# A change to a kernel

A Trainium2 kernel in raw Bass. Each change is traced through the code before it is run; then its result is given, and at the end why.

## The inputs

From the reference program:

~~~python
kernel_name = 'mk_gnn_preln_d4_gnn_r8_81ebe8'
~~~

The reference program's inputs, by name, type and shape:

~~~text
x: float32 [12500, 64]
src: int32 [212500]
dst: int32 [212500]
edge_attr_64: float32 [212500, 64]
edge_weight: float32 [212500]
L0_gnn_weight: float32 [16, 64]
L0_gnn_gamma: float32 [64]
L0_gnn_beta: float32 [64]
L1_gnn_weight: float32 [64, 64]
L1_gnn_bias: float32 [64]
L2_gnn_W1: float32 [64, 64]
L2_gnn_b1: float32 [64]
L2_gnn_W2: float32 [64, 64]
L2_gnn_b2: float32 [64]
L3_gnn_u: float32 [16, 64]
L3_gnn_W1a: float32 [128, 64]
L3_gnn_g1a: float32 [64]
L3_gnn_b1a: float32 [64]
L3_gnn_W1b: float32 [64, 64]
L3_gnn_g1b: float32 [64]
L3_gnn_b1b: float32 [64]
L3_gnn_W2a: float32 [192, 64]
L3_gnn_g2a: float32 [64]
L3_gnn_b2a: float32 [64]
L3_gnn_W2b: float32 [64, 64]
L3_gnn_g2b: float32 [64]
L3_gnn_b2b: float32 [64]
~~~

## The kernel

This version passes the check below. Parts that the changes do not touch are left out, as marked.

~~~python
from contextlib import ExitStack
import concourse.bass as bass
from concourse import mybir
F32 = mybir.dt.float32
BF16 = mybir.dt.bfloat16
I32 = mybir.dt.int32
I16 = mybir.dt.int16
ALU = mybir.AluOpType
ACT = mybir.ActivationFunctionType
AX = mybir.AxisListType.X
ENG = mybir.EngineType
P = 128
N = 12500
E = 212500
D = 64
# ... lines 16 to 21 left out
RING = 128
CHUNKS = RING // CH
UNIT = RING
TP = -(-NT // UNIT) * UNIT
ROUNDS = TP // UNIT
PAD = NP
LAG = 96
# ... lines 29 to 39 left out
CB = 8
DEEP = 5
NOWHERE = NP - 1
LOW = 1e30
TAIL = 32
# ... lines 45 to 50 left out
BUCKETS = NB + 1
RW = D + 1
REC = 2 * D + 3
REC_HID, REC_LANE, REC_DST = RW, RW + D, RW + D + 1
# ... lines 55 to 71 left out
def sems(nc, *names):
    return {n: new_semaphore(nc, n) for n in names}
# ... lines 74 to 77 left out
def allocate(nc, ctx):
# ... lines 79 to 85 left out
    m.both = arena[:, 0:BOTH]
# ... lines 87 to 111 left out
    m.onehot8 = m.work[:, 0:4 * CB * P].rearrange("p (c s f) -> p c s f", c=4, s=CB)
# ... lines 113 to 116 left out
    m.ew, m.bucket = tables[:, 0, :], tables[:, 1, :]
# ... lines 118 to 130 left out
    m.counters = sb("counters", [P, BUCKETS])
    m.onehot = sb("onehot", [P, 4, P])
    m.junk = sb("junk", [P, 2, P])
    m.gram = sb("gram", [D, RW])
    m.turned_gram = sb("turned_gram", [P, RW])
    m.scale_row, m.shift_row = sb("scale_row", [P, 2 * D]), sb("shift_row", [P, 2 * D])
# ... lines 137 to 144 left out
    m.iota_row = sb("iota_row", [P, P])
# ... lines 146 to 156 left out
    m.banks = ctx.enter_context(nc.psum_tensor("banks", [P, 8 * 512], F32))
    m.psum = [m.banks[:, i * 512:(i + 1) * 512] for i in range(8)]
# ... lines 159 to 165 left out
def constants(nc, m):
    with ExitStack() as ctx:
        s = sems(nc, "iotas", "blank")
        block = ctx.enter_context(nc.Block())
        @block.gpsimd
        def _(pool):
            g = nc.gpsimd
            g.iota(m.iota_row[:, :], pattern=[[1, P]], base=0, channel_multiplier=0,
# ... lines 174 to 178 left out
            pool.wait_ge(s["blank"], 4)
# ... lines 180 to 189 left out
        def _(dve):
            v = nc.vector
            v.memset(m.ident[:, :], 0.0).then_inc(s["blank"], 1)
            v.memset(m.ones[:, :], 1.0).then_inc(s["blank"], 1)
            v.memset(m.fold[:, :], 0.0).then_inc(s["blank"], 1)
            v.memset(m.x[:, NB - 1, :], 0.0).then_inc(s["blank"], 1)
            v.memset(m.zero[:, :], 0.0)
def plan_edges(nc, m, a):
    with ExitStack() as ctx:
        s = sems(nc, "src_in", "dst_in", "ew_in", "flat_in", "ends_in", "x_in", "numbers", "rows16", "rows_out", "index", "target",
                 "index_out", "keys", "tiles", "plan_out", "plan_in", "narrow", "bias", "less", "less_act", "halved", "hist",
                 "summed", "tiles_of", "upto_known", "blank", "lane", "ended", "rows", "rows_stored", "rows_back", "filled", "cleared")
# ... lines 202 to 211 left out
        less = sb("less", [P, BUCKETS + 1])
        hist = sb("hist", [P, BUCKETS])
        bias = sb("bias", [P, BUCKETS])
        base = sb("base", [P, BUCKETS])
        at = lambda n: m.both[:, n * TP:(n + 1) * TP]
        src_i, dst_i, tmp, tmp2, wide, lane_i, junk = (at(n) for n in range(7))
# ... lines 218 to 229 left out
        first_act = BUCKETS - ACT_BUCKETS
        @block.sync
        def _(sp):
# ... lines 233 to 239 left out
            sp.wait_ge(s["blank"], 3)
            sp.dma_start(sorted_tiles[:, LEAST:TS, :], m.blank_record[:, :].unsqueeze(1).to_broadcast([P, TS - LEAST, REC])
                         ).then_inc(s["filled"], 16)
            sp.wait_ge(s["tiles"], 5)
# ... lines 244 to 250 left out
            for b in range(NB):
                if b % 8 == 0:
                    ends = run_values(nc, ENG.SP, m.last_tile[0:1, b:min(b + 8, NB)], TS - 1)
                sp.dma_start(sorted_tiles[:, bass.ds(ends[b % 8], 1), :], m.blank_record[:, :].unsqueeze(1)).then_inc(s["filled"], 16)
# ... lines 255 to 259 left out
            for r, to in enumerate((m.sorted_block, m.sorted_bank[0:1, :])):
                sp.dma_start(to[:, 0:KT * P], m.plan_rows[3 + r, 0:KT * P].rearrange("(a k) -> a k", a=1)).then_inc(s["rows_back"], 16)
# ... lines 262 to 267 left out
        def _(act):
            act.wait_ge(s["bias"], 1)
            for b in range(first_act, BUCKETS):
                act.wait_ge(s["less_act"], b - first_act)
                nc.scalar.activation(junk_act, m.bucket[:, :], ACT.Sign, bias=bias[:, b:b + 1],
# ... lines 273 to 282 left out
        def _(pool):
            g = nc.gpsimd
            g.iota(tile_at[:, :], pattern=[[P * P, KT]], base=0, channel_multiplier=P,
                   allow_small_or_imprecise_dtypes=True).then_inc(s["numbers"], 1)
            g.iota(step_no[:, :], pattern=[[P, KC]], base=0, channel_multiplier=1,
                   allow_small_or_imprecise_dtypes=True).then_inc(s["numbers"], 1)
            g.iota(wide, pattern=[[1, TP]], base=0, channel_multiplier=0,
                   allow_small_or_imprecise_dtypes=True).then_inc(s["numbers"], 1)
# ... lines 291 to 297 left out
        def _(dve):
            v = nc.vector
            v.memset(m.blank_record[:, :], 0.0).then_inc(s["blank"], 1)
            dve.wait_ge(s["blank"], 1)
            v.memset(m.blank_record[:, REC_LANE:REC_LANE + 1], -1.0).then_inc(s["blank"], 1)
            v.memset(m.blank_record[:, REC_DST:REC].bitcast(I32), NOWHERE).then_inc(s["blank"], 1)
# ... lines 304 to 307 left out
            v.tensor_copy(m.bucket[:, :], sums).then_inc(s["narrow"], 1)
            v.tensor_copy(narrow, sums).then_inc(s["narrow"], 1)
            v.tensor_scalar(bias[:, :], m.block_base[:, 0:BUCKETS], -1.0 / P, 0.5, ALU.mult, ALU.add).then_inc(s["narrow"], 1)
# ... lines 311 to 314 left out
            v.scalar_tensor_tensor(tmp, tmp, float(NB), sums, ALU.mult, ALU.add).then_inc(s["narrow"], 1)
# ... lines 316 to 320 left out
            v.tensor_copy(junk, ends_i).then_inc(s["keys"], 1)
            dve.wait_ge(s["keys"], 2)
            dve.wait_ge(s["numbers"], 3)
            v.tensor_tensor(wide, wide, junk, ALU.add).then_inc(s["keys"], 1)
            dve.wait_ge(s["keys"], 3)
            def rows(done):
# ... lines 327 to 329 left out
                v.tensor_scalar(past[:, :], blk_of[:, :], float(NB), float(TP - NT), ALU.is_ge, ALU.mult).then_inc(s[done], 1)
                v.tensor_scalar(blk, blk_of[:, :], float(SPARE - 1), None, ALU.min).then_inc(s[done], 1)
                dve.wait_ge(s[done], 3)
                v.tensor_tensor(tile, tile_of[:, :], past[:, :], ALU.add).then_inc(s[done], 1)
# ... lines 334 to 336 left out
            for c in range(KC):
                dve.wait_ge(s["keys"], 3 + c)
                v.tensor_scalar(junk[:, 0:NT - 1], wide[:, 0:NT - 1], step_no[:, c:c + 1], 0.0, ALU.is_lt, ALU.add,
                                accum_out=tile_of[:, c:c + 1]).then_inc(s["keys"], 1)
            dve.wait_ge(s["keys"], 3 + KC)
            rows("tiles")
            v.memset(less[:, 0:1], 0.0).then_inc(s["less"], 1)
            v.memset(less[:, BUCKETS:BUCKETS + 1], float(TP)).then_inc(s["less"], 1)
            for b in range(1, first_act):
                dve.wait_ge(s["less"], b + 1)
                v.tensor_scalar(junk16, narrow, float(b), 0.0, ALU.is_lt, ALU.add,
# ... lines 348 to 352 left out
            v.scalar_tensor_tensor(m.pack[:, :, 1], tmp2, float(NB), sums, ALU.mult, ALU.add)
            dve.wait_ge(s["less"], first_act + 1)
            dve.wait_ge(s["less_act"], ACT_BUCKETS)
            part = less[:, first_act:BUCKETS]
            v.tensor_scalar(part, part, -0.5, TP / 2.0, ALU.mult, ALU.add).then_inc(s["halved"], 1)
            dve.wait_ge(s["halved"], 1)
            v.tensor_tensor(hist[:, :], less[:, 1:BUCKETS + 1], less[:, 0:BUCKETS], ALU.subtract).then_inc(s["hist"], 1)
            dve.wait_ge(s["summed"], 2)
            n = tiles_i[0:NB, :]
            v.tensor_scalar(n[:, 0:1], m.psum[1][0:NB, 0:1], float(P - 1), None, ALU.add).then_inc(s["tiles_of"], 1)
# ... lines 363 to 367 left out
            v.tensor_scalar(wide_tiles[0:NB, :], m.ones[0:NB, :], tiles_f[0:NB, :], None, ALU.mult).then_inc(s["tiles_of"], 1)
            dve.wait_ge(s["summed"], 3)
            before = m.psum[2][:, 0:BUCKETS]
            v.tensor_scalar(base[:, :], before, float(P), None, ALU.mult).then_inc(s["upto_known"], 1)
            v.tensor_scalar(m.last_tile[:, :], before[:, 1:BUCKETS], -1.0, None, ALU.add).then_inc(s["upto_known"], 1)
            v.tensor_copy(m.tiles_upto[:, :], before[:, 1:BUCKETS])
            dve.wait_ge(s["upto_known"], 2)
            v.tensor_tensor(m.counters[:, 0:NB], m.psum[0][:, 0:NB], base[:, 0:NB], ALU.add).then_inc(s["upto_known"], 1)
            v.tensor_scalar(m.counters[:, NB:BUCKETS], m.psum[0][:, NB:BUCKETS], float(TRASH), None, ALU.add).then_inc(s["upto_known"], 1)
            for c in range(KT):
                dve.wait_ge(s["ended"], c)
                v.tensor_scalar(m.junk[:, 0, 0:NB], base[:, 1:BUCKETS], tile_at[:, c:c + 1], 0.0, ALU.is_le, ALU.add,
# ... lines 380 to 386 left out
            v.tensor_scalar(bank, bank, float(BANK), None, ALU.mult).then_inc(s["rows"], 1)
# ... lines 388 to 390 left out
        def _(pe):
            pe.wait_ge(s["hist"], 1)
            nc.tensor.matmul(m.psum[0][:, 0:BUCKETS], m.upto[:, :], hist[:, :], start=True, stop=True).then_inc(s["summed"], 1)
            nc.tensor.matmul(m.psum[1][0:NB, 0:1], hist[:, 0:NB], m.ones[:, 0:1], start=True, stop=True).then_inc(s["summed"], 1)
            pe.wait_ge(s["tiles_of"], 4)
            nc.tensor.matmul(m.psum[2][:, 0:BUCKETS], wide_tiles[0:NB, :], m.upto[0:NB, 0:BUCKETS], start=True, stop=True
                             ).then_inc(s["summed"], 1)
def layer_norm(nc, m):
    with ExitStack() as ctx:
        s = sems(nc, "mean", "centred", "square", "variance", "rooted")
# ... lines 401 to 403 left out
        wide = lambda t: t.unsqueeze(2).to_broadcast([P, NB // 2, D])
        block = ctx.enter_context(nc.Block())
        @block.vector
        def _(dve):
            v = nc.vector
            for n, part in enumerate(halves):
                v.tensor_reduce(m.stat[:, part], m.x[:, part, :], AX, ALU.add).then_inc(s["mean"], 1)
                dve.wait_ge(s["mean"], 2 * n + 1)
                v.tensor_scalar(m.stat[:, part], m.stat[:, part], -1.0 / D, None, ALU.mult).then_inc(s["mean"], 1)
                dve.wait_ge(s["mean"], 2 * n + 2)
                v.tensor_tensor(centred[:, part, :], m.x[:, part, :], wide(m.stat[:, part]), ALU.add).then_inc(s["centred"], 1)
            for n, part in enumerate(halves):
                dve.wait_ge(s["square"], n + 1)
                v.tensor_reduce(m.stat2[:, part], h[:, part, :], AX, ALU.add).then_inc(s["variance"], 1)
                dve.wait_ge(s["variance"], 2 * n + 1)
                v.tensor_scalar(m.stat2[:, part], m.stat2[:, part], 1.0 / D, EPS, ALU.mult, ALU.add).then_inc(s["variance"], 1)
            for n, part in enumerate(halves):
# ... lines 421 to 423 left out
                v.scalar_tensor_tensor(h[:, part, :], centred[:, part, :], 0.0, wide(m.stat2[:, part]), ALU.max, ALU.mult)
# ... lines 425 to 433 left out
def group_of(array, group, lo=0, hi=GP, width=D):
    stride = array.shape[2]
    flat = array.rearrange("p b f -> p (b f)")
    part = flat[:, bass.ds(group * (GP * 2 * stride) + lo * 2 * stride, (hi - lo) * 2 * stride)]
    return part.rearrange("p (b f) -> p b f", f=stride)[:, :, 0:width]
def after(u, n=0):
# ... lines 440 to 442 left out
def in_pairs(engine, units, body, lead=None):
# ... lines 444 to 455 left out
def bring(nc, pool, sources, group, to):
    rows = to.rearrange("p (b f) -> p b f", f=D)
    if len(sources) == 1:
        return nc.gpsimd.tensor_copy(rows, group_of(sources[0], group))
    return nc.gpsimd.tensor_tensor(rows, group_of(sources[0], group), group_of(sources[1], group), ALU.add)
def node_product(nc, m, sources, weight, put):
    with ExitStack() as ctx:
        s = sems(nc, "brought", "turned", "columns", "product", "put", "partial")
# ... lines 464 to 474 left out
        def _(pe):
# ... lines 476 to 484 left out
            def multiply(i, n):
                g = 2 * i + n
                pe.wait_ge(s["put"], two_before(g))
                for b, (lo, hi) in enumerate(BANKS):
                    pe.wait_ge(s["columns"], after(g, b + 1))
                    for q in range(lo, hi):
                        to = m.psum[4 + n * 2 + b][:, (q - lo) * P:(q - lo + 1) * P]
                        last = nc.tensor.matmul(to, m.turned[n][:, q * P:(q + 1) * P], weight[:, :], start=True, stop=True)
# ... lines 493 to 513 left out
                    put(dve, s["partial"], g, b, m.psum[4 + n * 2 + b][:, 0:(hi - lo) * P]
                        .rearrange("p (b f) -> p b f", f=D)).then_inc(s["put"], 1)
            in_pairs(dve, GROUPS, body)
def put_rows(nc, to):
    return lambda dve, partial, g, b, rows: nc.vector.tensor_copy(group_of(to, g, *BANKS[b]), rows)
def row_over(m, b):
    lo, hi = BANKS[b]
    return m.shift_row[:, 0:D].unsqueeze(1).to_broadcast([P, 2 * (hi - lo), D])
def put_shifted_rows(nc, m, to):
    return lambda dve, partial, g, b, rows: nc.vector.tensor_tensor(group_of(to, g, *BANKS[b]), rows, row_over(m, b), ALU.add)
def put_shifted_rows_with_edges(nc, m, to):
    def put(dve, partial, g, b, rows):
        lo, hi = BANKS[b]
        has_edge = m.din[:, bass.ds(g * (2 * GP) + 2 * lo, 2 * (hi - lo))].unsqueeze(2).to_broadcast([P, 2 * (hi - lo), D])
        part = group_of(to, g, lo, hi)
        nc.vector.tensor_tensor(part, rows, row_over(m, b), ALU.add).then_inc(partial, 1)
        dve.wait_ge(partial, g * 2 + b + 1)
        return nc.vector.tensor_tensor(part, part, has_edge, ALU.mult)
    return put
def settle(engine):
    engine.nop(nofuse=True)
def run_values(nc, engine, ap, most):
    _, values = nc.values_load_multi_w_load_instructions(
        ap, engines=(engine,), min_val=0, max_val=most, skip_runtime_bounds_check_because="the plan bounds them")
    return values
def ahead(k, n):
    return k + 1 + n
def group(nc, engine, plan, row, k, most):
    return run_values(nc, engine, plan[32 * row:32 * row + 1, bass.ds(k, 8)], most)
def scatter_by_source(nc, m, a):
    with ExitStack() as ctx:
        s = sems(nc, "blank", "onehot", "z", "z_added", "cleared", "counted", "placed", "moved", "idx", "scaled", "row", "hid")
        rows_in = ring(nc, "rows_in", CHUNKS)
        attr_in = ring(nc, "attr_in", 2)
        scattered = ring(nc, "scattered", 2 * CH)
        block = ctx.enter_context(nc.Block())
# ... lines 550 to 556 stand in the diff
                sp.dma_start(m.row_ring[:, c * CH * P:(c + 1) * CH * P],
                             m.row_keys[bass.ds(i * (RING * P) + c * (CH * P), CH * P)].partition_broadcast(P)
                             ).then_inc(rows_in[c], 16)
            def attr(i, c):
                sp.dma_start(m.pair_ring[c % 2], a["attr_pairs"][:, bass.ds(i * (half * P) + c * (CH // 2 * P), CH // 2 * P)]
                             ).then_inc(attr_in[c % 2], 16)
            def both(i, c):
                sp.wait_ge(s["onehot"], i * RING + (c + CHUNKS - 1) * CH + 1 + EARLY)
                settle(sp)
                rows(i + 1, c)
                sp.wait_ge(s["hid"], i * half + (c + 1) * (CH // 2))
                settle(sp)
                attr(i, c + 2)
            for c in range(CHUNKS):
                rows(0, c)
            for c in range(2):
                attr(0, c)
            with sp.Fori(0, ROUNDS - 1) as i:
                for c in range(CHUNKS):
                    both(i, c)
            for c in range(CHUNKS - 2):
                both(ROUNDS - 1, c)
            for c in range(CHUNKS):
                sp.wait_ge(rows_in[c], 16 * (ROUNDS + (1 if c < CHUNKS - 2 else 0)))
        @block.vector
        def _(dve):
            v = nc.vector
# ... lines 584 to 590 stand in the diff
            v.sem_inc(s["idx"], 2)
            v.sem_inc(s["onehot"], EARLY)
            v.sem_inc(s["z_added"], SLACK)
            def beats(i, first, rank):
                blocks, slots = {}, {}
                def place(j):
                    t = i * RING + j
# ... lines 598 to 610 stand in the diff
                    turn = i * (3 * CHUNKS) + 3 * c
                    whole, lane, tile = (p[:, :] for p in m.place_i)
                    v.tensor_copy(whole, m.place[:, h:h + CH]).then_inc(s["moved"], 1)
                    dve.wait_ge(s["moved"], turn + 1)
                    v.tensor_scalar(lane, whole, P - 1, None, ALU.bitwise_and).then_inc(s["moved"], 1)
                    v.tensor_scalar(tile, whole, 7, None, ALU.arith_shift_right).then_inc(s["moved"], 1)
                    dve.wait_ge(s["row"], i * half + c * (CH // 2) + PAIRS_EARLY)
                    dve.wait_ge(s["moved"], turn + 3)
                    v.scalar_tensor_tensor(m.idx[:, to:to + CH], lane, float(TSS), tile, ALU.mult, ALU.add).then_inc(s["idx"], 1)
                def match(j):
                    k = i * RING + LAG + j
                    if (LAG + j) % 8 == 0:
                        for to, row, most in ((blocks, 0, SPARE - 1), (slots, 2, RING - 1)):
                            to.update(enumerate(group(nc, ENG.DVE, m.plan, row, k, most), j))
                    if (LAG + j) % CH == 0:
                        c = (LAG + j) // CH
                        dve.wait_ge(rows_in[c % CHUNKS], i * 16 + c // CHUNKS * 16 + 16)
                    dve.wait_ge(s["z"], ahead(k - 4, SLACK))
                    v.tensor_scalar(m.onehot[:, j % 4, :], m.row_ring[:, bass.ds(slots[j] * P, P)],
                                    m.block_part[:, bass.ds(blocks[j], 1)], None, ALU.is_equal).then_inc(s["onehot"], 1)
                def add(j):
                    k = i * RING + LAG + j
                    dve.wait_ge(s["z"], ahead(k, SLACK))
                    dve.wait_ge(s["z_added"], k + SLACK)
                    dve.wait_ge(s["cleared"], i * half + LAG // 2 + (j + 2) // 2)
                    z = m.z_ring[:, bass.ds(slots[j] * D, D)]
                    v.tensor_tensor(z, z, m.psum[j % 4][:, 0:D], ALU.add).then_inc(s["z_added"], 1)
                for j in range(first, RING + 2):
                    if j < RING:
                        if rank:
                            place(j)
                        match(j)
                        if rank:
                            count(j)
                    if j >= first + 2:
                        add(j - 2)
                    if rank and j < RING and j % CH == CH - 1:
                        aim(j // CH)
            beats(-1, RING - LAG, False)
# ... lines 650 to 653 left out
        def _(pe):
            pe.sem_inc(s["z"], SLACK)
            def beats(i, first, with_pairs):
                blocks = {}
                for j in range(first, RING):
                    k = i * RING + LAG + j
                    if (LAG + j) % 8 == 0:
                        blocks.update(enumerate(group(nc, ENG.PE, m.plan, 0, k, SPARE - 1), j))
                    if with_pairs and j % 2 == 0:
# ... lines 663 to 667 left out
                        nc.tensor.matmul(m.psum[4 + n % 4][:, 0:P], m.pair_ring[c % 2][:, n % 8 * P:(n % 8 + 1) * P],
                                         m.w_pair[:, :], start=True, stop=True).then_inc(s["hid"], 1)
                    pe.wait_ge(s["onehot"], ahead(k, EARLY))
                    pe.wait_ge(s["z_added"], ahead(k - 4, SLACK))
                    nc.tensor.matmul(m.psum[j % 4][:, 0:D], m.onehot[:, j % 4, :], m.support[:, bass.ds(blocks[j] * D, D)],
                                     start=True, stop=True).then_inc(s["z"], 1)
            beats(-1, RING - LAG, False)
# ... lines 675 to 677 left out
        def _(act):
            a_ = nc.scalar
            act.sem_inc(s["row"], PAIRS_EARLY)
            def pairs(i, first=False):
                for n in range(half):
# ... lines 683 to 687 left out
                    for e in range(2):
# ... lines 689 to 691 left out
                        done = a_.activation(out[:, slot + e, 0:D], z[:, e * D:(e + 1) * D], ACT.Copy,
                                             scale=m.ew[:, bass.ds(t + e, 1)])
                    done.then_inc(s["scaled"], 1)
                    a_.activation(out_i[:, slot:slot + 2, REC_LANE:REC], m.pack[:, bass.ds(t, 2), :], ACT.Copy)
                    act.wait_ge(s["hid"], q + 1)
                    a_.activation(out[:, slot:slot + 2, REC_HID:REC_HID + D],
# ... lines 698 to 704 left out
        def _(pool):
            with pool.Fori(0, ROUNDS) as i:
                for j in range(RING):
# ... lines 708 to 713 left out
                    nc.gpsimd.indirect_dma_start(m.sorted, bass.IndirectOffsetOnAxis(ap=m.idx[:, j % (4 * CH):j % (4 * CH) + 1], axis=0),
# ... lines 715 to 717 left out
def sum_by_source(nc, m, sums):
    with ExitStack() as ctx:
        s = sems(nc, "blank", "rest", "lo", "onehot", "room", "summed", "copied", "evacuated", "halfway", "whole", "dst_in")
# ... lines 721 to 729 left out
        tiles = lambda c: slice(c % DEEP * CB, c % DEEP * CB + CB)
        value = lambda c, n: rings[:, n, tiles(c), 0:RW]
        part = lambda c, n: upper[:, n, tiles(c), 0:RW, 1]
        arrived = lambda i, c: i * (chunks // DEEP * 16) + c // DEEP * 16 + 16
        @block.sync
        def _(sp):
            sp.dma_start(m.dst, m.dst_kept).then_inc(s["dst_in"], 16)
            with sp.Fori(0, BODIES) as i:
                for c in range(chunks):
                    n = i * chunks + c
                    sp.wait_ge(s["summed"], n * CB + CB)
                    settle(sp)
                    sp.dma_start(m.rings[:, c % DEEP * CB * REC:(c % DEEP + 1) * CB * REC],
                                 records[:, bass.ds(i * (BODY * REC) + c * (CB * REC), CB * REC)]).then_inc(rec_in[c % DEEP], 16)
                    last = bounded_values(nc, ENG.SP, m.sorted_block[:, bass.ds(n * CB + CB - 1, 1)], NB)[0]
# ... lines 745 to 748 left out
        def _(dve):
            v = nc.vector
            v.memset(m.banks[:, :], 0.0).then_inc(s["blank"], 1)
            v.sem_inc(s["rest"], 1)
            dve.wait_ge(s["blank"], 1)
            v.sem_inc(s["evacuated"], BANK_COUNT)
            with dve.Fori(0, BODIES) as i:
                for c in range(chunks):
                    n = i * chunks + c
                    dve.wait_ge(rec_in[c % DEEP], arrived(i, c))
                    dve.wait_ge(s["summed"], n * CB + CB)
                    v.tensor_tensor(value(c, 1), value(c, 0), part(c, 0), ALU.subtract).then_inc(s["rest"], 1)
                    v.tensor_tensor(m.onehot16[:, c % DEEP, :, :], m.iota_row[:, :].unsqueeze(1).to_broadcast([P, CB, P]),
                                    rings[:, 0, tiles(c), REC_LANE:REC_LANE + 1].to_broadcast([P, CB, P]),
                                    ALU.is_equal).then_inc(s["onehot"], 1)
# ... lines 764 to 766 left out
        def _(pe):
            pe.sem_inc(s["summed"], early)
            with pe.Fori(0, BODIES) as i:
                for c in range(chunks):
                    n = i * chunks + c
                    banks = run_values(nc, ENG.PE, m.sorted_bank[0:1, bass.ds(n * CB, CB)], (BANK_COUNT - 1) * BANK)
                    pe.wait_ge(s["room"], n * CB + CB)
                    pe.wait_ge(s["onehot"], n + 1)
                    pe.wait_ge(s["lo"], n + 1)
                    settle(pe)
                    for j in range(CB):
                        parts = upper[:, :, c % DEEP * CB + j, 0:RW, 1]
                        to = m.banks[:, bass.ds(banks[j], width)].rearrange("p (n f) -> p n f", n=3)
                        nc.tensor.matmul(to, m.onehot16[:, c % DEEP, j, :], parts,
                                         start=False, stop=False, skip_group_check=True).then_inc(s["summed"], 1)
        @block.scalar
        def _(act):
            a = nc.scalar
            act.sem_inc(s["whole"], BANK_COUNT)
            for b in range(NB):
                if b % 8 == 0:
                    ends = bounded_values(nc, ENG.Activation, m.tiles_upto[0:1, b:min(b + 8, NB)], TS)
                act.wait_ge(s["summed"], ends[b % 8] + early)
                act.wait_ge(s["whole"], b + 1)
                settle(act)
                a.activation(m.part_sums[:, b % BANK_COUNT, :], m.banks[:, bank_of(b)], ACT.Copy).then_inc(s["copied"], 1)
                act.wait_ge(s["copied"], b + 1)
                a.activation(m.banks[:, bank_of(b)], m.zero[:, 0:1].to_broadcast([P, width]), ACT.Copy).then_inc(s["evacuated"], 1)
        @block.gpsimd
        def _(pool):
            g = nc.gpsimd
            for b in range(NB):
                hi, mid, lo = (m.part_sums[:, b % BANK_COUNT, n * RW:(n + 1) * RW] for n in range(3))
                pool.wait_ge(s["copied"], b + 1)
                settle(pool)
                g.tensor_tensor(sums[:, b, :], hi, mid, ALU.add).then_inc(s["halfway"], 1)
                pool.wait_ge(s["halfway"], b + 1)
                g.tensor_tensor(sums[:, b, :], sums[:, b, :], lo, ALU.add).then_inc(s["whole"], 1)
            pool.wait_ge(s["whole"], BANK_COUNT + NB)
            g.tensor_copy(m.dout[:, :].unsqueeze(2), sums[:, :, D:RW])
def gather_by_tile(nc, m, a, layer):
    with ExitStack() as ctx:
        s = sems(nc, "blank", "onehot", "summed", "added", "sum", "message", "taken", "grammed", "gram_done")
# ... lines 810 to 821 left out
        def _(sp):
            with sp.Fori(0, ROUNDS) as i:
                for c in range(CHUNKS):
                    t = i * RING + c * CH
                    sp.wait_ge(s["summed"], t + CH + NB - RING + SLACK)
                    settle(sp)
                    sp.dma_start(m.idx[:, c * CH:(c + 1) * CH], index[:, bass.ds(t, CH)]).then_inc(idx_in[c], 16)
                    if layer == 1:
                        sp.wait_ge(s["grammed"], i * CHUNKS + c + 1)
                        settle(sp)
                        sp.dma_start(m.gram_ring[c % 2], a["attr_t"][:, bass.ds(i * (RING * D) + c * (CH * D), CH * D)]
                                     ).then_inc(attr_in[c % 2], 16)
                    else:
                        sp.dma_start(m.third_ring[:, 1, c * CH * D:(c + 1) * CH * D],
                                     a["attr_t"][:, bass.ds(i * (RING * D) + c * (CH * D), CH * D)]).then_inc(attr_in[c], 16)
        @block.vector
        def _(dve):
            v = nc.vector
            if layer == 1:
                v.memset(m.both[:, NB * 2 * D:SPARE * 2 * D], 0.0).then_inc(s["blank"], 1)
                v.memset(m.pair[:, :, 0:RW], 0.0).then_inc(s["blank"], 1)
            else:
                v.memset(m.both[:, NB * 2 * D:SPARE * 2 * D], 0.0).then_inc(s["blank"], 1)
                v.tensor_copy(m.pair[:, :, 0:D], m.h[:, :, 0:D]).then_inc(s["blank"], 1)
            if layer == 1:
                v.memset(slots.rearrange("p (s f) -> p s f", f=RW)[:, :, D:RW], 1.0).then_inc(s["blank"], 1)
            v.sem_inc(s["sum"], 2 * CH)
            v.sem_inc(s["added"], SLACK)
            v.sem_inc(s["onehot"], EARLY)
            def add_attr(i, j):
# ... lines 852 to 855 left out
                v.tensor_tensor(slot(j), slot(j), m.third_ring[:, 1, j * D:(j + 1) * D], ALU.add).then_inc(s["sum"], 1)
            def match(base, j, tiles, blocks):
                dve.wait_ge(s["summed"], base + j - 3 + SLACK)
                v.tensor_scalar(m.onehot[:, j % 4, :], m.iota_row[:, :], m.block_base[:, bass.ds(blocks[j], 1)],
                                targets[:, bass.ds(tiles[j], 1)], ALU.add, ALU.is_equal).then_inc(s["onehot"], 1)
            def add_block(base, j, blocks):
                k = base + j
                dve.wait_ge(s["summed"], ahead(k, SLACK))
                dve.wait_ge(s["added"], k + SLACK)
                rows = m.both[:, bass.ds(blocks[j] * (2 * D), width)]
                v.tensor_tensor(rows, rows, m.psum[j % 4][:, 0:width], ALU.add).then_inc(s["added"], 1)
            def beats(base, units, i):
                tiles, blocks = [], []
                for j in range(units + 2):
                    if j < units:
                        if j % 8 == 0:
                            blocks += group(nc, ENG.DVE, plan, 0, base + j, SPARE - 1)
                            tiles += group(nc, ENG.DVE, plan, 1, base + j, TP - 1)
                        if i is not None and layer == 2:
                            add_attr(i, j)
                        match(base, j, tiles, blocks)
# ... lines 877 to 880 left out
            with dve.Fori(0, LAG // TAIL) as i:
                beats(i * TAIL + TP, TAIL, None)
        @block.tensor
        def _(pe):
            pe.wait_ge(s["blank"], 3)
# ... lines 886 to 889 left out
            pe.sem_inc(s["summed"], SLACK)
            def step(base, j, slot_no):
                k = base + j
                pe.wait_ge(s["onehot"], ahead(k, EARLY))
                pe.wait_ge(s["added"], ahead(k - 4, SLACK))
                if layer == 2:
                    rows = m.third_ring[:, :, bass.ds(slot_no * D, D)]
                    to = m.psum[j % 4][:, 0:width].rearrange("p (a f) -> p a f", a=2)
                else:
                    rows, to = slots[:, bass.ds(slot_no * RW, width)], m.psum[j % 4][:, 0:width]
                nc.tensor.matmul(to, m.onehot[:, j % 4, :], rows, start=True, stop=True).then_inc(s["summed"], 1)
            def beats(i):
                for j in range(RING):
                    c = j // CH
                    if j % 8 == 0:
                        numbers = group(nc, ENG.PE, plan, 2, i * RING + j, RING - 1)
# ... lines 906 to 914 left out
                    else:
                        pe.wait_ge(s["message"], ahead(i * RING + j, EARLY))
                    step(i * RING, j, numbers[j % 8])
            with pe.Fori(0, ROUNDS) as i:
                beats(i)
            with pe.Fori(0, LAG // TAIL) as i:
                for j in range(TAIL):
                    if j % 8 == 0:
                        numbers = group(nc, ENG.PE, plan, 2, i * TAIL + TP + j, RING - 1)
                    step(i * TAIL + TP, j, numbers[j % 8])
            if layer == 1:
                nc.tensor.matmul(m.psum[GRAM][0:D, 0:RW], m.zero[:, 0:D], m.zero[:, 0:RW], start=False, stop=True,
                                 skip_group_check=True).then_inc(s["gram_done"], 1)
        @block.scalar
        def _(act):
            a_ = nc.scalar
            act.sem_inc(s["message"], EARLY)
            if layer == 2:
                a_.activation(m.pair[:, :, D:2 * D], m.zero[:, 0:D].unsqueeze(1).to_broadcast([P, NB, D]),
                              ACT.Copy).then_inc(s["blank"], 1)
                with act.Fori(0, ROUNDS) as i:
                    for j in range(RING):
                        act.wait_ge(s["sum"], i * RING + j + 1 + 2 * CH)
                        a_.activation(slot(j), slot(j), ACT.Relu).then_inc(s["message"], 1)
            else:
                act.wait_ge(s["gram_done"], 1)
                a_.activation(m.gram[:, 0:D], m.psum[GRAM][0:D, 0:D], ACT.Copy)
        @block.gpsimd
        def _(pool):
            with pool.Fori(0, ROUNDS) as i:
                for j in range(RING):
                    if j % CH == 0:
                        pool.wait_ge(idx_in[j // CH], i * 16 + 16)
                    pool.wait_ge(s["summed"], i * RING + j + NB - RING + SLACK)
                    settle(pool)
                    nc.gpsimd.indirect_dma_start(slot(j), None, m.table,
                                                 bass.IndirectOffsetOnAxis(ap=m.idx[:, j:j + 1], axis=0)
# ... lines 952 to 961 stand in the diff
        records = m.sorted.rearrange("(p t) f -> p (t f)", p=P)
        rec = m.fourth_recs.rearrange("p (s f) -> p s f", f=REC)
        rec_i = m.fourth_recs.bitcast(I32).rearrange("p (s f) -> p s f", f=REC)
        slots = m.fourth_ring.rearrange("p (s f) -> p s f", f=RW)
        tiles = lambda c: slice(c % 5 * CB, c % 5 * CB + CB)
        arrived = lambda i, c: i * (chunks // 5 * 16) + c // 5 * 16 + 16
        landed = lambda i, j: i * (BODY // SLOTS * 16) + j // SLOTS * 16 + 16
        @block.sync
        def _(sp):
            with sp.Fori(0, BODIES) as i:
                for c in range(chunks):
                    sp.wait_ge(s["sum"], i * BODY + c * CB + CB)
                    settle(sp)
                    sp.dma_start(m.fourth_recs[:, c % 5 * CB * REC:(c % 5 + 1) * CB * REC],
                                 records[:, bass.ds(i * (BODY * REC) + c * (CB * REC), CB * REC)]).then_inc(rec_in[c % 5], 16)
        @block.vector
        def _(dve):
# ... lines 979 to 1000 stand in the diff
                dve.wait_ge(s["added"], k + SLOTS)
                rows = m.both[:, bass.ds(blocks[j] * RW, RW)]
                v.tensor_tensor(rows[:, 0:D], rows[:, 0:D], m.psum[j % 4][:, 0:D], ALU.add).then_inc(s["added"], 1)
            with dve.Fori(0, BODIES) as i:
                blocks = []
                for j in range(BODY + 2):
                    if j < BODY:
                        if j % CB == 0:
                            blocks += run_values(nc, ENG.DVE, m.sorted_block[:, bass.ds(i * BODY + j, 8)], NB)
                            prepare(i, j // CB)
                        add_hid(i, j)
                    if j >= 2:
                        add_block(i, j - 2, blocks)
        @block.tensor
        def _(pe):
            pe.wait_ge(s["blank"], 2)
            nc.tensor.matmul(m.psum[GRAM][0:D, 0:RW], m.zero[:, 0:D], m.zero[:, 0:RW], start=True, stop=False, skip_group_check=True)
            pe.sem_inc(s["summed"], SLOTS)
            with pe.Fori(0, BODIES) as i:
                for j in range(BODY):
                    k, c = i * BODY + j, j // CB
                    pe.wait_ge(s["message"], k + 1)
                    row = slots[:, j % SLOTS, :]
                    nc.tensor.matmul(m.psum[GRAM][0:D, 0:RW], row[:, 0:D], row, start=False, stop=False, skip_group_check=True)
                    if j % CB == 0:
                        pe.wait_ge(s["onehot"], i * chunks + c + 1)
                    pe.wait_ge(s["added"], ahead(k - 4, SLOTS))
                    nc.tensor.matmul(m.psum[j % 4][:, 0:D], m.onehot8[:, c % 4, j % CB, :], row[:, 0:D],
                                     start=True, stop=True).then_inc(s["summed"], 1)
            nc.tensor.matmul(m.psum[GRAM][0:D, 0:RW], m.zero[:, 0:D], m.zero[:, 0:RW], start=False, stop=True,
                             skip_group_check=True).then_inc(s["gram_done"], 1)
        @block.scalar
        def _(act):
            with act.Fori(0, BODIES) as i:
                for j in range(BODY):
                    act.wait_ge(s["sum"], ahead(i * BODY + j, SLOTS))
                    row = slots[:, j % SLOTS, 0:D]
                    nc.scalar.activation(row, row, ACT.Relu).then_inc(s["message"], 1)
            act.wait_ge(s["gram_done"], 1)
            nc.scalar.activation(m.gram[:, 0:RW], m.psum[GRAM][0:D, 0:RW], ACT.Copy)
        @block.gpsimd
        def _(pool):
            with pool.Fori(0, BODIES) as i:
                for j in range(BODY):
                    if j % CB == 0:
                        pool.wait_ge(rec_in[j // CB % 5], arrived(i, j // CB))
                    pool.wait_ge(s["summed"], i * BODY + j + 1)
                    settle(pool)
                    nc.gpsimd.indirect_dma_start(slots[:, j % SLOTS, 0:D], None, m.table,
                                                 bass.IndirectOffsetOnAxis(ap=rec_i[:, j % SLOTS, REC_DST:REC], axis=0)
                                                 ).then_inc(gathered[j % SLOTS], 16)
# ... lines 1052 to 1054 left out
def load_parameters(nc, m, a):
    with ExitStack() as ctx:
        s = sems(nc, "blank", "loaded", "u_done")
# ... lines 1058 to 1066 left out
        def _(dve):
            v = nc.vector
            for w in m.w.values():
                v.memset(w[:, :], 0.0).then_inc(s["blank"], 1)
            v.memset(m.w_pair[:, :], 0.0).then_inc(s["blank"], 1)
            v.memset(signs, 0.0).then_inc(s["blank"], 1)
# ... lines 1073 to 1078 left out
            v.tensor_tensor(m.w["hamilton"][:, :], m.w["hamilton"][:, :], signs, ALU.mult)
# ... lines 1080 to 1082 left out
        def _(sp):
            n = 0
            def load(to, frm):
                sp.dma_start(to, frm).then_inc(s["loaded"], 16)
# ... lines 1087 to 1095 left out
            sp.wait_ge(s["blank"], len(WEIGHTS) + 2)
# ... lines 1097 to 1105 left out
def columns_of(nc, m, terms, to, func=ACT.Copy, bias=None):
# ... lines 1107 to 1109 left out
    with ExitStack() as ctx:
        s = sems(nc, "brought", "turned", "columns", "product", "put")
# ... lines 1112 to 1149 left out
        def _(act):
            a = nc.scalar
            kw = {} if bias is None else {"bias": bias[:, :]}
            part = lambda g, lo, hi: to[:, bass.ds(g * (GP * P) + lo * P, (hi - lo) * P)]
# ... lines 1154 to 1173 left out
def product_of_columns(nc, m, frm, weight, to, bias=None):
    with ExitStack() as ctx:
        s = sems(nc, "product", "put")
        block = ctx.enter_context(nc.Block())
        @block.tensor
        def _(pe):
            def body(i, n):
                g = 2 * i + n
                pe.wait_ge(s["put"], two_before(g))
                for b, (lo, hi) in enumerate(BANKS):
                    nc.tensor.matmul(m.psum[n * 2 + b][:, 0:(hi - lo) * P], weight[:, :],
                                     frm[:, bass.ds(g * (GP * P) + lo * P, (hi - lo) * P)],
# ... lines 1186 to 1189 left out
        def _(act):
            kw = {} if bias is None else {"bias": bias[:, :]}
            def body(i, n):
                g = 2 * i + n
                for b, (lo, hi) in enumerate(BANKS):
                    act.wait_ge(s["product"], g * 2 + b + 1)
                    settle(act)
                    nc.scalar.activation(to[:, bass.ds(g * (GP * P) + lo * P, (hi - lo) * P)],
# ... lines 1198 to 1200 left out
def add_columns(nc, m, frm):
    with ExitStack() as ctx:
        s = sems(nc, "brought", "turned", "put")
        block = ctx.enter_context(nc.Block())
        @block.gpsimd
        def _(pool):
            def body(i, n):
# ... lines 1208 to 1210 left out
                nc.gpsimd.tensor_copy(m.together[n], frm[:, bass.ds(g * (GP * P), GP * P)]).then_inc(s["brought"], 1)
# ... lines 1212 to 1227 left out
        def _(dve):
            def body(i, n):
                g = 2 * i + n
                for b, (lo, hi) in enumerate(BANKS):
                    dve.wait_ge(s["turned"], after(g, b + 1))
                    x = group_of(m.x, g, lo, hi)
                    nc.vector.tensor_tensor(x, x, m.psum[n * 2 + b][:, 0:(hi - lo) * P].rearrange("p (b f) -> p b f", f=D),
                                            ALU.add).then_inc(s["put"], 1)
            in_pairs(dve, GROUPS, body)
def batch_norm(nc, m, t, gamma, beta, func):
    with ExitStack() as ctx:
        s = sems(nc, "stats", "step", "folded", "rooted")
# ... lines 1240 to 1245 left out
        def _(dve):
# ... lines 1247 to 1254 left out
            v.tensor_tensor(c[0], mv[:, 0:1], m.share[:, :], ALU.mult).then_inc(s["step"], 1)
# ... lines 1256 to 1260 left out
            v.tensor_tensor(c[2], c[2], c[2], ALU.mult).then_inc(s["step"], 1)
            dve.wait_ge(s["step"], 5)
            v.tensor_tensor(c[2], c[2], mv[:, 1:2], ALU.add).then_inc(s["step"], 1)
            dve.wait_ge(s["step"], 6)
            v.tensor_tensor(c[0], c[2], m.share[:, :], ALU.mult).then_inc(s["step"], 1)
            dve.wait_ge(s["folded"], 2)
            v.tensor_scalar(c[3], m.psum[1][:, 0:1], EPS, None, ALU.add).then_inc(s["step"], 1)
# ... lines 1268 to 1270 left out
            v.tensor_tensor(m.col["scale"][:, :], c[3], gamma[:, :], ALU.mult).then_inc(s["step"], 1)
            dve.wait_ge(s["step"], 10)
            v.tensor_tensor(c[2], c[1], m.col["scale"][:, :], ALU.mult).then_inc(s["step"], 1)
# ... lines 1274 to 1281 left out
        def _(act):
# ... lines 1283 to 1285 left out
            nc.scalar.activation(t[:, 0:Q * P], t[:, 0:Q * P], func, bias=m.col["shift"][:, :],
                                 scale=m.col["scale"][:, :])
def scale_by_degree_out(nc, m):
    with ExitStack() as ctx:
        s = sems(nc, "step", "rooted")
        block = ctx.enter_context(nc.Block())
        @block.vector
        def _(dve):
# ... lines 1294 to 1299 left out
            v.tensor_tensor(h, h, m.stat[:, :].unsqueeze(2).to_broadcast([P, NB, D]), ALU.mult)
# ... lines 1301 to 1304 left out
def keep_table(nc, m, rows, low_beyond=False):
    with ExitStack() as ctx:
        s = sems(nc, "low", "kept")
# ... lines 1308 to 1315 left out
        def _(dve):
            if low_beyond:
                v = nc.vector
                low = m.stat[:, 0:1]
                v.tensor_scalar(low, m.valid[:, :], -1.0, LOW, ALU.add, ALU.mult).then_inc(s["low"], 1)
                dve.wait_ge(s["low"], 1)
                v.tensor_scalar(rows[:, NB - 1, :], rows[:, NB - 1, :], low, None, ALU.add).then_inc(s["low"], 1)
def finish_second_layer(nc, m):
    with ExitStack() as ctx:
        s = sems(nc, "step", "rooted")
# ... lines 1326 to 1328 left out
        def _(dve):
            v = nc.vector
            v.tensor_copy(m.din[:, :].unsqueeze(2), m.pair[:, :, D:RW]).then_inc(s["step"], 1)
# ... lines 1332 to 1336 left out
            v.tensor_tensor(work, m.pair[:, :, 0:D], m.stat[:, :].unsqueeze(2).to_broadcast([P, NB, D]),
                            ALU.mult).then_inc(s["step"], 1)
            v.tensor_tensor(m.x[:, :, :], m.x[:, :, :], m.row["l1_bias"][:, :].unsqueeze(1).to_broadcast([P, NB, D]),
                            ALU.add).then_inc(s["step"], 1)
            dve.wait_ge(s["step"], 5)
            v.tensor_tensor(m.x[:, :, :], m.x[:, :, :], work, ALU.add)
# ... lines 1343 to 1346 left out
def norm_rows(nc, dve, m, s, first, mean, square, count):
# ... lines 1348 to 1355 left out
    link(v.tensor_scalar(mu, mean, 1.0 / count, None, ALU.mult))
    link(v.tensor_tensor(tmp, mu, mu, ALU.mult))
    link(v.tensor_scalar(var, square, 1.0 / count, None, ALU.mult))
    link(v.tensor_tensor(var, var, tmp, ALU.subtract))
    link(v.tensor_scalar(var, var, 0.0, EPS, ALU.max, ALU.add))
    return n, mu, var, tmp, link
def rows_of_norm(nc, dve, s, m, gamma, beta, mu, var, tmp, link):
    v = nc.vector
    link(v.reciprocal(tmp, m.small[:, 3 * D:4 * D]))
    link(v.tensor_tensor(m.scale_row[:, 0:D], tmp, gamma[:, :], ALU.mult))
    link(v.tensor_copy(m.scale_row[:, D:P], m.scale_row[:, 0:D]))
    link(v.tensor_tensor(tmp, mu, m.scale_row[:, 0:D], ALU.mult))
    link(v.tensor_tensor(m.shift_row[:, 0:D], beta[:, :], tmp, ALU.subtract))
    link(v.tensor_copy(m.shift_row[:, D:P], m.shift_row[:, 0:D]))
def norm_of_edge_input(nc, m):
    with ExitStack() as ctx:
        s = sems(nc, "step", "ready", "brought", "group", "sums", "kept", "turned", "scaled", "formed",
# ... lines 1373 to 1379 left out
        def _(dve):
# ... lines 1381 to 1383 left out
            v.tensor_scalar(m.h[:, NB - 1, :], m.h[:, NB - 1, :], m.valid[:, :], None, ALU.mult).then_inc(s["ready"], 1)
            dve.wait_ge(s["ready"], 3)
            v.tensor_tensor(left, m.h[:, :, 0:D], m.din[:, :].unsqueeze(2).to_broadcast([P, NB, D]),
                            ALU.mult).then_inc(s["ready"], 1)
# ... lines 1388 to 1390 left out
            v.tensor_scalar(m.turned_gram[:, 0:D], m.psum[1][:, 0:D], m.twice[:, :], None, ALU.mult).then_inc(s["scaled"], 1)
            v.tensor_copy(m.turned_gram[:, D:RW], m.psum[1][:, D:RW]).then_inc(s["scaled"], 1)
            dve.wait_ge(s["scaled"], 2)
            v.tensor_scalar(wide_sum, m.ones[:, :], m.turned_gram[:, D:RW], None, ALU.mult).then_inc(s["scaled"], 1)
            dve.wait_ge(s["formed"], 1)
            v.tensor_tensor(prod, m.psum[2][0:D, 0:D], m.w1a[0:D, :], ALU.mult).then_inc(s["squares"], 1)
            dve.wait_ge(s["formed"], 2)
            v.tensor_tensor(prod_ea, m.psum[3][0:D, 0:D], m.w1a_ea[:, :], ALU.mult).then_inc(s["squares"], 1)
# ... lines 1399 to 1402 left out
            v.tensor_tensor(m.w["l3_h"][:, :], m.w["l3_h"][:, :], m.scale_row[:, :], ALU.mult)
# ... lines 1404 to 1445 left out
def norm_of_edge_output(nc, m):
    with ExitStack() as ctx:
        s = sems(nc, "step", "widened", "formed", "squares", "products", "rooted", "mean")
# ... lines 1449 to 1452 left out
        def _(dve):
            v = nc.vector
            v.tensor_scalar(wide_sum, m.ones[0:D, :], m.gram[:, D:RW], None, ALU.mult).then_inc(s["widened"], 1)
            dve.wait_ge(s["formed"], 1)
            v.tensor_tensor(prod, m.psum[0][0:D, 0:D], w[0:D, 0:D], ALU.mult).then_inc(s["squares"], 1)
# ... lines 1458 to 1480 left out
def store(nc, m, out):
    with ExitStack() as ctx:
        s = sems(nc, "stored")
# ... lines 1484 to 1580 left out
~~~

## The check

Each version is built for the chip and then run in the instruction-level simulator with its race detector on. The run must end, and the outputs must be finite and agree with the reference within bounds. A version can fail by a data race, a semaphore race, a deadlock, NaN or inf, wrong values, a read of memory that it has not written, or a refusal by the build. The simulator fills memory that was never written with NaN and refuses most reads of bytes that still belong to an earlier tile. The race detector takes semaphore waits and drains, with what follows from them, as order. Queue order serves between TensorE's matmuls and transposes, except in the row-tile case below; on another engine it does not order a compute instruction's write after an earlier compute instruction's read, whatever the distance. It also counts as data races, when nothing orders them, two engines on one PSUM bank and 32-partition quadrant, reads included; two matmuls from different row tiles of one tiling mode into one bank and quadrant; and two Pool instructions in which different Q7 cores both read or both write the same 16 partitions, the cores being counted from each operand's start partition. A wait on an engine's compute instruction covers its earlier compute instructions. Most reads of SBUF or PSUM bytes last written under another tensor's name are refused, padding included.

## Change 1, to the kernel above

~~~diff
--- before.py
+++ after.py
@@ -550,7 +550,7 @@
         out = m.out_ring.rearrange("p (s f) -> p s f", f=REC)
         out_i = m.out_ring.bitcast(I32).rearrange("p (s f) -> p s f", f=REC)
         half = RING // 2
-        before = LAG - RING
+        numbers = m.psum[7][:, 2 * P:2 * P + BUCKETS]
         @block.sync
         def _(sp):
             def rows(i, c):
@@ -584,7 +584,8 @@
             v.memset(m.z_ring, 0.0).then_inc(s["blank"], 1)
             v.memset(out[:, :, D:RW], 1.0).then_inc(s["blank"], 1)
             v.memset(m.support[:, NB * D:SPARE * D], 0.0).then_inc(s["blank"], 1)
-            dve.wait_ge(s["blank"], 3)
+            v.tensor_copy(numbers, m.iota_row[:, 0:BUCKETS]).then_inc(s["blank"], 1)
+            dve.wait_ge(s["blank"], 4)
             v.sem_inc(s["cleared"], half)
             v.sem_inc(s["placed"], LAG + EARLY)
             v.sem_inc(s["counted"], LAG + EARLY + 1)
@@ -598,13 +599,13 @@
                     dve.wait_ge(s["counted"], t + LAG + EARLY + 1)
                     if j % CH == 0:
                         dve.wait_ge(s["idx"], i * CHUNKS + j // CH + 1)
-                    v.scalar_tensor_tensor(m.junk[:, j % 2, 0:BUCKETS], m.iota_row[:, 0:BUCKETS], m.bucket[:, bass.ds(t, 1)],
+                    v.scalar_tensor_tensor(m.junk[:, j % 2, 0:BUCKETS], numbers, m.bucket[:, bass.ds(t, 1)],
                                            m.counters[:, :], ALU.is_equal, ALU.mult,
                                            accum_out=m.place[:, j % (2 * CH):j % (2 * CH) + 1]).then_inc(s["placed"], 1)
                 def count(j):
                     t = i * RING + j
                     dve.wait_ge(s["placed"], t + LAG + EARLY + 1)
-                    v.scalar_tensor_tensor(m.counters[:, :], m.iota_row[:, 0:BUCKETS], m.bucket[:, bass.ds(t, 1)],
+                    v.scalar_tensor_tensor(m.counters[:, :], numbers, m.bucket[:, bass.ds(t, 1)],
                                            m.counters[:, :], ALU.is_equal, ALU.add).then_inc(s["counted"], 1)
                 def aim(c):
                     h, to = c % 2 * CH, c % 4 * CH
@@ -952,10 +953,12 @@
                                                  ).then_inc(gathered[j % 32], 16)
 def gather_by_source(nc, m):
     with ExitStack() as ctx:
-        s = sems(nc, "blank", "taken", "onehot", "summed", "added", "sum", "message", "gram_done")
+        s = sems(nc, "blank", "taken", "onehot", "summed", "added", "sum", "message", "gram_done", "copied")
         rec_in = ring(nc, "rec_in", 5)
         block = ctx.enter_context(nc.Block())
         GRAM = 4
+        lanes, scale = m.psum[7][:, 0:P], m.psum[7][:, P:P + D]
+        hid_of = lambda n: m.psum[5 + n % 2][:, :].rearrange("p (s f) -> p s f", f=D)
         SLOTS = 5 * CB
         gathered = ring(nc, "gathered", SLOTS)
         chunks = BODY // CB
@@ -979,22 +982,25 @@
             v = nc.vector
             v.memset(m.sums, 0.0).then_inc(s["blank"], 1)
             v.memset(slots[:, :, D:RW], 1.0).then_inc(s["blank"], 1)
+            v.tensor_copy(lanes, m.iota_row[:, :]).then_inc(s["copied"], 1)
+            v.tensor_copy(scale, m.scale_row[:, 0:D]).then_inc(s["copied"], 1)
+            dve.wait_ge(s["copied"], 2)
             v.sem_inc(s["sum"], SLOTS)
             v.sem_inc(s["added"], SLOTS)
             def prepare(i, c):
                 n = i * chunks + c
                 dve.wait_ge(rec_in[c % 5], arrived(i, c))
-                hid = rec[:, tiles(c), REC_HID:REC_HID + D]
-                v.tensor_tensor(hid, hid, m.scale_row[:, 0:D].unsqueeze(1).to_broadcast([P, CB, D]), ALU.mult).then_inc(s["taken"], 1)
+                v.tensor_tensor(hid_of(c), rec[:, tiles(c), REC_HID:REC_HID + D], scale.unsqueeze(1).to_broadcast([P, CB, D]),
+                                ALU.mult).then_inc(s["taken"], 1)
                 dve.wait_ge(s["summed"], n * CB + (SLOTS - 3 * CB))
-                v.tensor_tensor(m.onehot8[:, c % 4, :, :], m.iota_row[:, :].unsqueeze(1).to_broadcast([P, CB, P]),
+                v.tensor_tensor(m.onehot8[:, c % 4, :, :], lanes.unsqueeze(1).to_broadcast([P, CB, P]),
                                 rec[:, tiles(c), REC_LANE:REC_LANE + 1].to_broadcast([P, CB, P]),
                                 ALU.is_equal).then_inc(s["onehot"], 1)
                 dve.wait_ge(s["taken"], n + 1)
             def add_hid(i, j):
                 dve.wait_ge(gathered[j % SLOTS], landed(i, j))
                 to = slots[:, j % SLOTS, 0:D]
-                v.tensor_tensor(to, to, rec[:, j % SLOTS, REC_HID:REC_HID + D], ALU.add).then_inc(s["sum"], 1)
+                v.tensor_tensor(to, to, hid_of(j // CB)[:, j % CB, :], ALU.add).then_inc(s["sum"], 1)
             def add_block(i, j, blocks):
                 k = i * BODY + j
                 dve.wait_ge(s["summed"], ahead(k, SLOTS))
~~~

### Trace

1. The hunks, in order.
   - Scatter names: `before` goes. `numbers = m.psum[7][:, 2 * P:2 * P + BUCKETS]` comes, in bank 7 from column 256.
   - Scatter vector preamble: a `tensor_copy` of the iota row into `numbers`, with the "blank" wait raised from 3 to 4.
   - `place` and `count`: the first input moves from SBUF `m.iota_row` to PSUM `numbers`.
   - `gather_by_source` names: semaphore "copied", `lanes` (bank 7, columns 0 to 127), `scale` (bank 7, columns 128 to 191), `hid_of` (banks 5 and 6).
   - Gather vector preamble: two copies into bank 7 and a wait on "copied".
   - `prepare`: the scaled product goes to `hid_of(c)` instead of in place, and `scale` and `lanes` are read from PSUM.
   - `add_hid`: reads `hid_of(j // CB)` instead of the record ring.

2. Removed name. Is `before` still used? The printed lines of `scatter_by_source` do not use it. `plan_edges` has its own `before`, set locally. Some scatter lines are left out, so nothing more can be said; the printed code shows no use.

3. Shapes and legality of `numbers`. N = 12500 over 128 partitions gives 98 blocks, so BUCKETS = NB + 1 is 99. Columns 256 to 354 lie inside the 512 fp32 columns of bank 7. The copy writes fp32, a 4-byte dtype. In `place` the tensor inputs are `numbers` (PSUM) and `m.counters` (SBUF); the scalar is `m.bucket[:, bass.ds(t, 1)]` in SBUF. That is one PSUM tensor input, which the Trainium skill's PSUM page allows for VectorE. `count` has the same operands.

4. Is `numbers` written before its first read? The copy increments "blank" as the fourth increment, and `dve.wait_ge(s["blank"], 4)` stands before any beat. The three memsets keep their increments, so 3 + 1 = 4 is reached. The write is ordered before `place` and `count`.

5. Who else uses bank 7 in `scatter_by_source`? The tensor engine's beat holds `nc.tensor.matmul(m.psum[4 + n % 4][:, 0:P], m.pair_ring[c % 2][:, n % 8 * P:(n % 8 + 1) * P], ...).then_inc(s["hid"], 1)`. For n % 4 = 3 the target is `m.psum[7][:, 0:128]`. Since a pair is issued on even j, half = 64 pairs a round go over banks 4, 5, 6, 7 in turn, and 16 of them write bank 7. The output has 128 partitions, so all four quadrants are written. The columns differ from `numbers`, so the data do not overlap.

6. Does disjointness of columns save it? The Trainium skill's PSUM page says that two engines on one bank and quadrant at once collide whether or not the bytes are disjoint, reads included. The check counts the same as a data race. So the question is only whether the matmul and the DVE reads are ordered.

7. Ordering, by hand. On the vector queue beat j runs `place(j)`, `match(j)`, `count(j)`, `add(j - 2)`, and on the last beat of each chunk `aim` too. `place` waits on "counted" and sometimes "idx"; `count` waits on "placed". Those are increments of the vector engine itself. `match` waits on "z" for k - 4, and `add` waits on "z" for k. On the tensor queue beat j runs the pair matmul (even j) and then the match matmul, which waits on "onehot" for k.
   - Take a pair matmul into bank 7 at some even j. It is issued after the tensor engine's step j - 1, which needs only "onehot" of j - 1. The vector engine raises that in `match(j - 1)` and then goes straight to `count(j - 1)`, which reads `numbers`. No increment that follows `count(j - 1)` has to arrive before the pair matmul can start.
   - In the other direction, `count(j - 1)` waits on nothing that comes after the pair matmul of beat j: "placed" comes from `place(j - 1)`. The same holds for `place(j)`, with `match(j)` needing "z" of k - 4, a step before the pair.
   - So the read in `count(j - 1)` and the write in the pair matmul of j can run in the same cycles.

8. Could the left-out lines 663 to 667 order them? They stand before the pair matmul and would hold the waits for the attribute chunk and for a free PSUM slot. The printed names that fit are `attr_in` and "row", raised by the DMA and, for "row", evidently by the scalar engine. Ordering would take a wait that covers `count` of that beat, such as one on "counted", and also the reverse: the vector engine's next `place` and `count` would have to come behind the pair matmul, for instance by a wait on "hid", which the printed bodies do not hold. With `count` unheld by "hid", a matmul launched after one `count` still meets the following `place`. The suspicion stands.

9. Scalar engine on bank 7. Its beat waits `act.wait_ge(s["hid"], q + 1)` and issues an activation into the record slot's hid part, whose source line is left out but answers the product of that pair matmul. For every fourth pair that would be a read of bank 7 beside the vector engine's reads of `numbers`. Read against read also counts, and neither printed `place` nor `count` waits on "row". This is a second pair in conflict.

10. `gather_by_source`, bank use. The match matmuls go to `m.psum[j % 4]`, banks 0 to 3, and GRAM is bank 4. `hid_of` holds 512 / 64 = 8 = CB rows per bank, a full bank, in banks 5 and 6; bank 7 holds `lanes` and `scale` up to column 191. The scalar engine reads only bank 4. No second engine is on banks 5 to 7, so no conflict arises there.

11. `gather_by_source`, operands and order. Every instruction there has one PSUM tensor input: `scale` beside the records, `lanes` beside REC_LANE, `hid_of` beside the slot. The two copies are covered by `dve.wait_ge(s["copied"], 2)`. `dve.wait_ge(s["taken"], n + 1)` orders the product before `add_hid`.

12. Reuse of a hid bank: is the write of chunk c ordered after the reads of chunk c - 2? Before `prepare(c)` at j = 8c, `add_block` has waited "summed" for unit 8c - 3. That matmul waits "message", whose activation waits "sum" of unit 8c - 3, which covers earlier `add_hid` reads up to 8c - 9. At a loop edge the two extra trips, BODY + 2, wait out the last units. This closes.

13. Weighing. The gather half holds. The scatter half puts a table read at every beat in bank 7, which the tensor engine writes at every fourth pair, with no wait between them in either direction. The conflict is there on any schedule as far as order goes, and the detector looks at order. Values would be right without the collision, so the forecast is a PSUM bank conflict reported as a data race.

Verdict before the run: it fails with a data race (chance of passing: 4 in 100).

### Result

The version failed with a data race.

~~~text
PsumBankConflict: PSUM bank conflict (core 0): PE WRITE(banks) and the earlier DVE READ(banks) both use PSUM bank 7, partitions 0-31, and nothing orders them: the earlier instruction is DVE instruction #377 and engine PE is only synchronized with DVE instructions through #376.
Prior Instruction I-5003 : DVE TensorScalarPtr wait:S[placed_56]>=R[DVE_tmp_4926] out=[dt.float32@counters_set:[[99, 128], [1, 99]]] in=[dt.float32@banks_set+3840:[[4096, 128], [1, 99]], dt.float32@edge_tables_set:R[DVE_tmp_4986][[6656, 128], [1, 1]], dt.float32@counters_set:[[99, 128], [1, 99]]] op0=AluOpType.is_equal reverse0=False op1=AluOpType.add reverse1=False apply_transpose=False is_tensor_scalar_addr=False is_scalar_tensor_tensor=True is_tensor_tensor_scan=False negate_second_output=False  update:S[counted_55]++1
Current Instruction I-11782 :  PE Matmult wait:S[row_60]>=R[PE_tmp_11779] out=[dt.float32@banks_set+3584:[[4096, 128], [1, 128]]] in=[dt.float32@w_pair_set:[[128, 128], [1, 128]], dt.float32@arena_set+14976:[[29384, 128], [1, 128]]] start_tensor_calc=True stop_tensor_calc=True tile_size=(128, 128) tile_position=(0, 0)  update:S[hid_61]++1
~~~

## Trying a fix

Step 7 found this fault: DVE #377 is the counted increment reading numbers at banks+3840, the PE Matmult writes banks+3584, both bank 7. Step 9's scalar reads forbid it too. The table needs a DVE-only bank; two-bank match products free bank 3.

~~~diff
--- before.py
+++ after.py
@@ -551,5 +551,5 @@
         out_i = m.out_ring.bitcast(I32).rearrange("p (s f) -> p s f", f=REC)
         half = RING // 2
-        numbers = m.psum[7][:, 2 * P:2 * P + BUCKETS]
+        numbers = m.psum[3][:, 0:BUCKETS]
         @block.sync
         def _(sp):
@@ -636,5 +636,5 @@
                     dve.wait_ge(s["cleared"], i * half + LAG // 2 + (j + 2) // 2)
                     z = m.z_ring[:, bass.ds(slots[j] * D, D)]
-                    v.tensor_tensor(z, z, m.psum[j % 4][:, 0:D], ALU.add).then_inc(s["z_added"], 1)
+                    v.tensor_tensor(z, z, m.psum[j % 2][:, 0:D], ALU.add).then_inc(s["z_added"], 1)
                 for j in range(first, RING + 2):
                     if j < RING:
@@ -670,6 +670,6 @@
                                          m.w_pair[:, :], start=True, stop=True).then_inc(s["hid"], 1)
                     pe.wait_ge(s["onehot"], ahead(k, EARLY))
-                    pe.wait_ge(s["z_added"], ahead(k - 4, SLACK))
-                    nc.tensor.matmul(m.psum[j % 4][:, 0:D], m.onehot[:, j % 4, :], m.support[:, bass.ds(blocks[j] * D, D)],
+                    pe.wait_ge(s["z_added"], ahead(k - 2, SLACK))
+                    nc.tensor.matmul(m.psum[j % 2][:, 0:D], m.onehot[:, j % 4, :], m.support[:, bass.ds(blocks[j] * D, D)],
                                      start=True, stop=True).then_inc(s["z"], 1)
             beats(-1, RING - LAG, False)
~~~

Bank 3 is then used by the vector engine alone. Each match matmul waits for add k - 2 before it reuses its bank, and the even round length keeps the parity. The new risk is a deadlock, but match(j) precedes add(j - 2), which needs only the product of k - 2, so the chain advances. Left-out waits on "row" and a hidden fault in the gather half leave some doubt. Chance of passing: 88 in 100.

The patched version passed the check.

The run confirms the move to bank 3 together with two-bank products; the patched version was not run on a chip. It is a cure that keeps the whole change. The match product of k now waits for the add of k - 2; before, its wait named k - 4, and "onehot" of k already covered the add of k - 3. That the vector engine alone uses bank 3 is read from the printed lines; the lines with the scalar engine's sources are left out. The forecast's "needs only the product of k - 2" is false: `add` also waits on "z_added" and "cleared". "Step 9's scalar reads" rests on a left-out source line.

## Why change 1 failed

The Trainium skill's PSUM page gives the rule: two engines on one bank and quadrant need an order between them, whatever the columns and whether they read or write. Before the change `place` and `count` read the table from SBUF, and in the printed loop the vector engine touched only banks 0 to 3, where "z" and "z_added" order it with the match products. A chip would be harmed whenever the accesses overlap: the page reports PSUM_COLLISION and wrong read data.

The trace in hindsight. Step 7 decided it. Its claim that step j - 1 "needs only" "onehot" is false: that step also waits on "z_added" for k - 5, but that add comes before `match(j - 1)`, so the gap stays. Step 8 guessed at left-out waits; the message shows that the pair matmul waits on "row". Step 9 rests on a left-out source line and no run shows it; in the patched version `numbers` has left bank 7, so that pair is gone too. Step 13's "no wait between them in either direction" is false: the tensor engine's wait on "onehot" orders earlier `place` and `count` reads before later pair matmuls, and the message has PE synchronized with DVE through #376. Only the reads after that point, and before the vector engine has waited for "z" of that beat's match product, are unordered.

Step 11's "Every instruction there has one PSUM tensor input" is too wide: the memsets and the two copies into bank 7 have none. None of the printed vector instructions there has more than one, so the operands are legal. Step 12 is true: the last read of chunk c - 2 is unit 8c - 9, and unit 8c - 3's "sum" covers `add_hid` through 8c - 3, so there is room to spare. The pass settles it for the checker, as it does steps 10 and 11.

To carry over. When an operand moves from SBUF into PSUM, list every PSUM access of the other engines that can run beside it, matmul targets and scalar reads and writes alike, with each modulo worked out, and require an order between engines for each shared bank and quadrant, even where the columns are disjoint.
